# A change to a kernel

A Trainium2 kernel in raw Bass. Each change is traced through the code before it is run; then its result is given, and at the end why.

## The inputs

From the reference program:

~~~python
kernel_name = 'mk_dlrm_tower_d1_rec_r8_4526d2'
~~~

The reference program's inputs, by name, type and shape:

~~~text
dense_ctx: float32 [512, 16]
ids: int32 [512, 32]
tbl_0: float32 [1250, 32]
tbl_1: float32 [1250, 32]
tbl_2: float32 [1250, 32]
tbl_3: float32 [125000, 32]
tbl_4: float32 [12500, 32]
tbl_5: float32 [1250, 32]
tbl_6: float32 [1000, 32]
tbl_7: float32 [12500, 32]
tbl_8: float32 [1250, 32]
tbl_9: float32 [1000, 32]
tbl_10: float32 [1250, 32]
tbl_11: float32 [125000, 32]
tbl_12: float32 [125000, 32]
tbl_13: float32 [1250, 32]
tbl_14: float32 [1250, 32]
tbl_15: float32 [1000, 32]
tbl_16: float32 [125000, 32]
tbl_17: float32 [125000, 32]
tbl_18: float32 [1250, 32]
tbl_19: float32 [1000, 32]
tbl_20: float32 [1250, 32]
tbl_21: float32 [1000, 32]
tbl_22: float32 [1000, 32]
tbl_23: float32 [12500, 32]
tbl_24: float32 [125000, 32]
tbl_25: float32 [1250, 32]
tbl_26: float32 [12500, 32]
tbl_27: float32 [1250, 32]
tbl_28: float32 [125000, 32]
tbl_29: float32 [1000, 32]
tbl_30: float32 [1000, 32]
tbl_31: float32 [1250, 32]
W_top1: float32 [272, 512]
b_top1: float32 [512]
W_top2: float32 [512, 256]
b_top2: float32 [256]
W_top3: float32 [256, 1]
L0_rec_filter_0: float32 [1, 1024, 128]
L0_rec_filter_1: float32 [1, 4096, 128]
~~~

## The kernel

This version passes the check below.

~~~python
import numpy as np
import concourse.bass as bass
from concourse import mybir
from contextlib import ExitStack
P = 128
BATCH, FIELDS, COLS, FEATS = 512, 32, 32, 128
BT = BATCH // P
J = 4
UPT = COLS // J
UNITS = BT * UPT
W = J * P
REP = P // FIELDS
CHUNKS = (FIELDS // 2) // REP
LAST = CHUNKS
PARTS = [(0, 2), (2, CHUNKS), (LAST, LAST + 1)]
LOADS = [3, 2, 1]
SPLIT = PARTS[0][1]
HB = 4
SPT = FIELDS // HB
STEPS = J * SPT
SUMS = 2
YB = 6
TR = 2 * J
OWNERS = ["SVSVSVSV", "SVSSVSSV"]
OWNER = "".join(OWNERS[j // 2] for j in range(J))
ROWS = max(o.count("S") for o in OWNERS) * HB
MLP1, MLP2, DENSE = 512, 256, 16
MLP_TILES = [(0, BT - 1), (BT - 1, BT)]
AT_PERMUTE, AT_TRANSPOSE, AT_EVACUATE = 1, 5, 7
AT_PRODUCT = [0, 8, 9]
AT_LAYER1 = [10, 12, 14, 19, 22]
AT_Z_HI, AT_Z_LO = 1, 4
AT_HI5, AT_LO5, AT_HI, AT_LO, AT_Z1 = 11, 15, 21, 23, 25
AT_FINISH = [15, 24, 27]
EARLY = UPT - 2
GATHERS = [8, 6, 6, 6, 6, 0, 0, 0]
MAC0, SCALED0, SUMS0, FINISHED0 = YB * HB, YB * SUMS, TR, 1
def steps_of(who, q):
    if q < 0:
        return -sum(OWNER[i % STEPS] == who for i in range(q + 1, 0))
    return sum(OWNER[i % STEPS] == who for i in range(q + 1))
MACS_PU = HB * steps_of("V", STEPS - 1)
SCALED_PU = SUMS * steps_of("S", STEPS - 1)
def tree(n):
    sizes = []
    while n > 2:
        sizes.append((n, n // 2))
        n -= n // 2
    return sizes
TREES = [tree(o.count("S") * HB - SUMS) for o in OWNERS]
LEVELS_PU = sum(len(x) for x in TREES)
def bank_before(q):
    n = UPT * STEPS
    return q - YB if q >= YB else max(x for x in range(n - YB, n) if x % YB == q) - n
def tower(nc, ids, tables, w1a, w1b, w1s, f1, eye, dense_t, wt1, bt1, wt2, bt2, wt3, out):
    f32, f32r, i32 = mybir.dt.float32, mybir.dt.float32r, mybir.dt.int32
    ALU, ACT, AX = mybir.AluOpType, mybir.ActivationFunctionType, mybir.AxisListType
    ctx = ExitStack()
    with ctx:
        def sb(name, shape, dt=f32):
            return ctx.enter_context(nc.sbuf_tensor(name, shape, dt))
        def sem(name):
            return ctx.enter_context(nc.semaphore(name))
        ids_all = sb("ids_all", [P, BT, FIELDS], i32)
        ids_next = sb("ids_next", [P, FIELDS], i32)
        rows = sb("rows", [P, FIELDS, COLS])
        x = sb("x", [P, UPT, J, FIELDS])
        ident = sb("ident", [P, P])
        xt = sb("xt", [P, P])
        xt_dram = nc.dram_tensor("xt_dram", (2 * FIELDS, J, P), f32, kind="Internal").ap()
        f0 = sb("f0", [P, CHUNKS, FEATS])
        f0s = sb("f0s", [P, FEATS])
        f0p = sb("f0p", [P, FEATS], f32r)
        a_rows = sb("a_rows", [P, W])
        b_rows = sb("b_rows", [P, CHUNKS + 1, W])
        z = sb("z", [P, CHUNKS + 1, W])
        f0_hi = sb("f0_hi", [P, SPLIT, FEATS], f32r)
        f0_lo = sb("f0_lo", [P, SPLIT, FEATS], f32r)
        z_hi = sb("z_hi", [P, SPLIT, W], f32r)
        z_lo = sb("z_lo", [P, SPLIT, W], f32r)
        zp = sb("zp", [P, W], f32r)
        f1_hi = sb("f1_hi", [P, FIELDS * FEATS], f32r)
        f1_lo = sb("f1_lo", [P, FIELDS * FEATS], f32r)
        cur_hi = sb("cur_hi", [P, 2, W], f32r)
        cur_lo = sb("cur_lo", [P, 2, W], f32r)
        acc = sb("acc", [P, 2, SUMS, J, FEATS])
        scaled = sb("scaled", [P, TR, ROWS, FEATS])
        sums = sb("sums", [P, 2, J, FEATS])
        total = sb("total", [P, J, FEATS])
        scratch = scaled[:, :, :, :].rearrange("p t r n -> p (t r n)")
        f1_raw = scratch[:, 0:FIELDS * FEATS]
        fa, fb = [scratch[:, (FIELDS + o * CHUNKS) * FEATS:(FIELDS + (o + 1) * CHUNKS) * FEATS]
                  .rearrange("p (c n) -> p c n", n=FEATS) for o in range(2)]
        z1 = sb("z1", [P, J, P])
        z2 = sb("z2", [P, J, FEATS])
        z1_all = sb("z1_all", [P, BT * P])
        z2_all = sb("z2_all", [P, BT + 1, FEATS])
        z2_t = sb("z2_t", [P, BATCH])
        dense_sb = sb("dense_sb", [DENSE, BATCH])
        wt1_sb = sb("wt1_sb", [P, 2, MLP1])
        wt1_d = sb("wt1_d", [DENSE, MLP1])
        wt2_sb = sb("wt2_sb", [P, MLP1 // P, MLP2])
        wt3_sb = sb("wt3_sb", [P, MLP2 // P])
        bt1_sb = sb("bt1_sb", [P, MLP1 // P])
        bt2_sb = sb("bt2_sb", [P, MLP2 // P])
        h1_size, h2_size = MLP1 // P * BATCH, MLP2 // P * BATCH
        h1 = scratch[:, 0:h1_size].rearrange("p (k b) -> p k b", b=BATCH)
        h2 = scratch[:, h1_size:h1_size + h2_size].rearrange("p (k b) -> p k b", b=BATCH)
        y_row = scratch[0:1, h1_size + h2_size:h1_size + h2_size + BATCH]
        y_ps = [ctx.enter_context(nc.psum_tensor(f"y_ps{i}", [P, HB, FEATS], f32)) for i in range(YB)]
        cur_ps = ctx.enter_context(nc.psum_tensor("cur_ps", [P, W], f32))
        xt_ps = ctx.enter_context(nc.psum_tensor("xt_ps", [P, W], f32))
        def mlp_ps(g, bank, shared_bank, m):
            lo_t, hi_t = MLP_TILES[g]
            flat = y_ps[bank + m if g == 0 else shared_bank][:, :, :].rearrange("p h n -> p (h n)")
            return flat[:, 0:(hi_t - lo_t) * P] if g == 0 else flat[:, m * P:(m + 1) * P]
        def h1_ps(g, m):
            return mlp_ps(g, 0, 0, m)
        def h2_ps(g, m):
            return mlp_ps(g, MLP1 // P, 1, m)
        ids_in = sem("ids_in")
        eye_in = sem("eye_in")
        f0_in = sem("f0_in")
        f1_in = sem("f1_in")
        mlp_in = sem("mlp_in")
        f0_folded = sem("f0_folded")
        f0_parted = sem("f0_parted")
        f1_hi_done = sem("f1_hi_done")
        f1_split = sem("f1_split")
        ids_staged = sem("ids_staged")
        gathered = sem("gathered")
        permuted = sem("permuted")
        transposed = sem("transposed")
        xt_ready = sem("xt_ready")
        xt_stored = sem("xt_stored")
        ab_loaded = [sem(f"ab{part}_loaded") for part in range(len(PARTS))]
        products = sem("products")
        f0_split = sem("f0_split")
        z_hi_done = sem("z_hi_done")
        z_lo_done = sem("z_lo_done")
        hi5_done = sem("hi5_done")
        lo5_done = sem("lo5_done")
        cur_done = sem("cur_done")
        hi_done = sem("hi_done")
        lo_done = sem("lo_done")
        z1_added = sem("z1_added")
        z1_reduced = sem("z1_reduced")
        y_ready = sem("y_ready")
        macs = sem("macs")
        scaled_done = sem("scaled_done")
        pool_chain = sem("pool_chain")
        sums_done = sem("sums_done")
        finish_chain = sem("finish_chain")
        finished = sem("finished")
        z2_reduced = sem("z2_reduced")
        cleared = sem("cleared")
        z2t_ready = sem("z2t_ready")
        z2t_copied = sem("z2t_copied")
        h1_ready = sem("h1_ready")
        h1_done = sem("h1_done")
        h2_ready = sem("h2_ready")
        h2_done = sem("h2_done")
        row_ready = sem("row_ready")
        row_copied = sem("row_copied")
        out_stored = sem("out_stored")
        block = ctx.enter_context(nc.Block())
        def batch_tiles(engine, body):
            with engine.Fori(0, BT - 1) as t:
                body(t, False)
            body(BT - 1, True)
        @block.sync
        def _(sp):
            sp.dma_start(ids_all[:, :, :], ids.rearrange("(t p) f -> p t f", p=P)).then_inc(ids_in, 16)
            sp.dma_start(ident[:, :], eye).then_inc(eye_in, 16)
            sp.dma_start(fa[:, :, :], w1a).then_inc(f0_in, 16)
            sp.dma_start(fb[:, :, :], w1b).then_inc(f0_in, 16)
            sp.dma_start(f0s[:, :], w1s).then_inc(f0_in, 16)
            sp.dma_start(f1_raw.rearrange("m (h n) -> m h n", n=FEATS),
                         f1.rearrange("(h m) n -> m h n", m=FEATS)).then_inc(f1_in, 16)
            sp.dma_start(wt1_sb[:, :, :], wt1[0:2 * P, :].rearrange("(k p) n -> p k n", p=P)).then_inc(mlp_in, 16)
            sp.dma_start(wt1_d[:, :], wt1[2 * P:2 * P + DENSE, :]).then_inc(mlp_in, 16)
            sp.dma_start(wt2_sb[:, :, :], wt2.rearrange("(k p) n -> p k n", p=P)).then_inc(mlp_in, 16)
            sp.dma_start(wt3_sb[:, :], wt3).then_inc(mlp_in, 16)
            sp.dma_start(bt1_sb[:, :], bt1).then_inc(mlp_in, 16)
            sp.dma_start(bt2_sb[:, :], bt2).then_inc(mlp_in, 16)
            sp.dma_start(dense_sb[:, :], dense_t).then_inc(mlp_in, 16)
            def spread(unit):
                first = isinstance(unit, int)
                here, stored, made, *read = [v if first else sp.to_reg(v) for v in (
                    unit + 1, unit * 32 + 32, unit * len(PARTS), *(unit * (16 * n) for n in LOADS))]
                if not first:
                    for part in range(len(PARTS)):
                        sp.wait_ge(ab_loaded[part], read[part])
                sp.wait_ge(xt_ready, here)
                for half in range(2):
                    dst = xt_dram[half * FIELDS:(half + 1) * FIELDS, :, :]
                    sp.dma_start(bass.AP(dst.tensor, dst.offset, [[P, J], [W, FIELDS], [1, P]]),
                                 xt[:, :]).then_inc(xt_stored, 16)
                if not first:
                    sp.wait_ge(products, made)
                def bring(dst, field, turn, part):
                    src = xt_dram[field:field + FIELDS, :, :]
                    sp.dma_start(dst, bass.AP(src.tensor, src.offset, [[turn * W, REP], [W, FIELDS], [1, W]])
                                 ).then_inc(ab_loaded[part], 16)
                sp.wait_ge(xt_stored, stored)
                bring(a_rows[:, :], 0, 0, 0)
                for part, (lo_c, hi_c) in enumerate(PARTS):
                    for c in range(lo_c, hi_c):
                        bring(b_rows[:, c, :], REP * c, 0 if c == LAST else 1, part)
            spread(0)
            with sp.Fori(1, UNITS) as unit:
                spread(unit)
            sp.wait_ge(row_copied, 1)
            sp.dma_start(out.rearrange("b o -> o b"), y_row).then_inc(out_stored, 16)
            sp.wait_ge(out_stored, 16)
        @block.gpsimd
        def _(pool):
            def gather(h, ids_tile):
                pool.indirect_dma_start(
                    out=rows[:, h, :], out_offset=None, in_=tables[h],
                    in_offset=bass.IndirectOffsetOnAxis(ap=ids_tile[:, h:h + 1], axis=0)).then_inc(gathered, 16)
            pool.wait_ge(ids_in, 16)
            for h in range(FIELDS):
                gather(h, ids_all[:, 0, :])
            nc.gpsimd.memset(sums[:, 1, :, :], 0.0).then_inc(sums_done, SUMS0)
            def add_up(unit, u, pair, staged=None):
                if staged is not None:
                    pool.wait_ge(ids_staged, staged)
                last_step = (u * J + 2 * pair + 2) * SPT - 1
                pool.wait_ge(scaled_done, (unit - u) * SCALED_PU + (SCALED0 + SUMS * steps_of("S", last_step)))
                first = (u % 2) * J + 2 * pair
                t = scaled[:, first:first + 2, SUMS:ROWS, :]
                level = sum(len(x) for x in TREES[:pair])
                for n, half in TREES[pair]:
                    nc.gpsimd.tensor_tensor(t[:, :, 0:half, :], t[:, :, 0:half, :], t[:, :, n - half:n, :],
                                            ALU.add).then_inc(pool_chain, 1)
                    level += 1
                    pool.wait_ge(pool_chain, unit * LEVELS_PU + level)
                if pair == 0:
                    pool.wait_ge(finished, unit + 1)
                nc.gpsimd.tensor_tensor(sums[:, u % 2, 2 * pair:2 * pair + 2, :], t[:, :, 0, :], t[:, :, 1, :],
                                        ALU.add).then_inc(sums_done, 2)
            def body(t, last):
                h = 0
                for u in range(UPT):
                    unit = t * UPT + u
                    if u == 0 and not last:
                        pool.wait_ge(permuted, t * 2 + 2)
                        nc.gpsimd.tensor_copy(ids_next[:, :], ids_all[:, t + 1, :]).then_inc(ids_staged, 1)
                    for pair in range(2):
                        add_up(unit, u, pair, t + 1 if u == 0 and pair == 0 and not last else None)
                        if not last:
                            for _ in range(GATHERS[u] // 2):
                                gather(h, ids_next)
                                h += 1
            batch_tiles(pool, body)
        @block.tensor
        def _(pe):
            def transpose(unit, dg, need):
                pe.wait_ge(permuted, need)
                if not isinstance(unit, int) or unit > 0:
                    pe.wait_ge(xt_ready, unit)
                nc.tensor.transpose(xt_ps[:, 0:P], x[:, dg, :, :], ident[:, :]).then_inc(transposed, 1)
            def layer1(unit, c, first=False):
                if c == 0 and not first:
                    pe.wait_ge(z1_added, unit)
                    pe.wait_ge(lo_done, unit)
                    pe.wait_ge(hi_done, unit)
                if c < SPLIT:
                    pe.wait_ge(z_lo_done, unit + 1)
                    nc.tensor.matmul(cur_ps[:, :], f0_hi[:, c, :], z_hi[:, c, :], start=(c == 0), stop=False)
                    nc.tensor.matmul(cur_ps[:, :], f0_lo[:, c, :], z_hi[:, c, :], start=False, stop=False)
                    nc.tensor.matmul(cur_ps[:, :], f0_hi[:, c, :], z_lo[:, c, :], start=False, stop=False)
                elif c < CHUNKS:
                    pe.wait_ge(products, unit * len(PARTS) + (c // 2 + 1))
                    nc.tensor.matmul(cur_ps[:, :], f0[:, c, :], z[:, c, :], start=False, stop=False)
                else:
                    pe.wait_ge(lo5_done, unit + 1)
                    nc.tensor.matmul(cur_ps[:, :], f0p[:, :], zp[:, :], start=False, stop=True).then_inc(cur_done, 1)
            pe.wait_ge(eye_in, 16)
            transpose(0, 0, 1)
            transpose(1, 1, 1)
            pe.wait_ge(f0_split, 2)
            pe.wait_ge(f0_parted, 3)
            for c in range(CHUNKS + 1):
                layer1(0, c, first=True)
            pe.wait_ge(f1_split, 1)
            def body(t, last):
                for u in range(UPT):
                    unit = t * UPT + u
                    look, look2 = not (last and u == UPT - 1), not (last and u >= UPT - 2)
                    for q in range(STEPS):
                        j, c = q // SPT, q % SPT
                        step = u * STEPS + q
                        if look2 and q == AT_TRANSPOSE:
                            dg = (u + 2) % UPT
                            transpose(unit + 2, dg, t * 2 + (3 if u + 2 >= UPT else 1 if dg < EARLY else 2))
                        if look and q in AT_LAYER1:
                            layer1(unit + 1, AT_LAYER1.index(q))
                        if q == 0:
                            pe.wait_ge(hi_done, unit + 1)
                            pe.wait_ge(lo_done, unit + 1)
                        before = bank_before(step)
                        if OWNER[before % STEPS] == "V":
                            pe.wait_ge(macs, t * (UPT * MACS_PU) + (MAC0 + HB * steps_of("V", before)))
                        else:
                            pe.wait_ge(scaled_done, t * (UPT * SCALED_PU) + (SCALED0 + SUMS * steps_of("S", before)))
                        bank = y_ps[step % YB][:, :, :].rearrange("p h n -> p (h n)")
                        cols = slice(c * W, (c + 1) * W)
                        hi = cur_hi[:, u % 2, j * P:(j + 1) * P]
                        lo = cur_lo[:, u % 2, j * P:(j + 1) * P]
                        nc.tensor.matmul(bank, hi, f1_hi[:, cols], start=True, stop=False)
                        nc.tensor.matmul(bank, hi, f1_lo[:, cols], start=False, stop=False)
                        nc.tensor.matmul(bank, lo, f1_hi[:, cols], start=False, stop=True).then_inc(y_ready, 1)
            batch_tiles(pe, body)
            pe.wait_ge(mlp_in, 16 * 7)
            pe.wait_ge(macs, MAC0 + UNITS * MACS_PU)
            pe.wait_ge(scaled_done, SCALED0 + UNITS * SCALED_PU)
            pe.wait_ge(z1_reduced, BT)
            pe.wait_ge(xt_ready, UNITS)
            for g, (lo_t, hi_t) in enumerate(MLP_TILES):
                b = slice(lo_t * P, hi_t * P)
                if g == 1:
                    pe.wait_ge(z2t_copied, 1)
                    pe.wait_ge(h1_done, MLP1 // P)
                    pe.wait_ge(h2_done, MLP2 // P)
                pe.wait_ge(z2_reduced, hi_t + 1)
                for t in range(lo_t, hi_t):
                    last = nc.tensor.transpose(xt_ps[:, t * P:(t + 1) * P], z2_all[:, t + 1, :], ident[:, :])
                last.then_inc(z2t_ready, 1)
                for m in range(MLP1 // P):
                    cols = slice(m * P, (m + 1) * P)
                    if g == 0:
                        nc.tensor.matmul(h1_ps(g, m), wt1_sb[:, 0, cols], z1_all[:, b], start=True, stop=False)
                        nc.tensor.matmul(h1_ps(g, m), wt1_d[:, cols], dense_sb[:, b], start=False, stop=False)
                for m in range(MLP1 // P):
                    cols = slice(m * P, (m + 1) * P)
                    if g == 1:
                        nc.tensor.matmul(h1_ps(g, m), wt1_sb[:, 0, cols], z1_all[:, b], start=True, stop=False)
                        nc.tensor.matmul(h1_ps(g, m), wt1_d[:, cols], dense_sb[:, b], start=False, stop=False)
                    if m == 0:
                        pe.wait_ge(z2t_copied, g + 1)
                    nc.tensor.matmul(h1_ps(g, m), wt1_sb[:, 1, cols], z2_t[:, b], start=False,
                                     stop=True).then_inc(h1_ready, 1)
                for m in range(MLP2 // P):
                    for k in range(MLP1 // P):
                        pe.wait_ge(h1_done, g * (MLP1 // P) + k + 1)
                        last = nc.tensor.matmul(h2_ps(g, m), wt2_sb[:, k, m * P:(m + 1) * P], h1[:, k, b],
                                                start=(k == 0), stop=(k == MLP1 // P - 1))
                    last.then_inc(h2_ready, 1)
                for k in range(MLP2 // P):
                    pe.wait_ge(h2_done, g * (MLP2 // P) + k + 1)
                    last = nc.tensor.matmul(cur_ps[0:1, b], wt3_sb[:, k:k + 1], h2[:, k, b],
                                            start=(k == 0), stop=(k == MLP2 // P - 1))
                last.then_inc(row_ready, 1)
        @block.scalar
        def _(act):
            def evacuate(unit, first=False):
                act.wait_ge(transposed, unit + 1)
                if not first:
                    act.wait_ge(xt_stored, unit * 32)
                nc.scalar.copy(xt[:, :], xt_ps[:, 0:P]).then_inc(xt_ready, 1)
            def z_high(unit):
                act.wait_ge(products, unit * len(PARTS) + 1)
                nc.scalar.copy(z_hi[:, :, :], z[:, 0:SPLIT, :]).then_inc(z_hi_done, 1)
            def hi5(unit):
                act.wait_ge(products, unit * len(PARTS) + len(PARTS))
                nc.scalar.copy(zp[:, :], z[:, LAST, :]).then_inc(hi5_done, 1)
            def hi(unit, parity):
                act.wait_ge(cur_done, unit + 1)
                nc.scalar.activation(cur_hi[:, parity, :], cur_ps[:, :], ACT.Relu).then_inc(hi_done, 1)
            def permute(a, b):
                nc.scalar.copy(x[:, a:b, :, :].rearrange("p g j h -> p (g j) h"),
                               rows[:, :, a * J:b * J].rearrange("p h d -> p d h")).then_inc(permuted, 1)
            act.preload_act_table(ACT.Relu)
            act.sem_inc(scaled_done, SCALED0)
            act.wait_ge(f1_in, 16)
            nc.scalar.copy(f1_hi[:, :], f1_raw).then_inc(f1_hi_done, 1)
            act.wait_ge(gathered, 16 * FIELDS)
            permute(0, EARLY)
            evacuate(0, first=True)
            evacuate(1)
            z_high(0)
            hi5(0)
            hi(0, 0)
            def body(t, last):
                for u in range(UPT):
                    unit = t * UPT + u
                    look, look2 = not (last and u == UPT - 1), not (last and u >= UPT - 2)
                    for q in range(STEPS):
                        j, c = q // SPT, q % SPT
                        step = u * STEPS + q
                        if u == EARLY and not last and q == AT_PERMUTE:
                            act.wait_ge(gathered, t * (16 * FIELDS) + 2 * 16 * FIELDS)
                            act.wait_ge(macs, unit * MACS_PU + MAC0)
                            act.wait_ge(scaled_done, unit * SCALED_PU + SCALED0)
                            permute(0, EARLY)
                        if u == 0 and q == AT_PERMUTE:
                            act.wait_ge(macs, unit * MACS_PU + MAC0)
                            act.wait_ge(scaled_done, unit * SCALED_PU + SCALED0)
                            permute(EARLY, UPT)
                        if look2 and q == AT_EVACUATE:
                            evacuate(unit + 2)
                        if look and q == AT_Z_HI:
                            z_high(unit + 1)
                        if look and q == AT_HI5:
                            hi5(unit + 1)
                        if look and q == AT_HI:
                            hi(unit + 1, (u + 1) % 2)
                        if OWNER[q] != "S":
                            continue
                        if c == 0:
                            act.wait_ge(sums_done, unit * J + (j + 1))
                        act.wait_ge(y_ready, t * (UPT * STEPS) + (step + 1))
                        row = HB * OWNER[j * SPT:q].count("S")
                        for r in range(HB):
                            h = c * HB + r
                            mul = nc.scalar.mul(scaled[:, (u % 2) * J + j, row + r, :],
                                                y_ps[step % YB][:, r, :], x[:, u, j, h:h + 1])
                            if (r + 1) % (HB // SUMS) == 0:
                                mul.then_inc(scaled_done, 1)
            batch_tiles(act, body)
            for g, (lo_t, hi_t) in enumerate(MLP_TILES):
                b = slice(lo_t * P, hi_t * P)
                act.wait_ge(z2t_ready, g + 1)
                nc.scalar.copy(z2_t[:, b], xt_ps[:, b]).then_inc(z2t_copied, 1)
                for m in range(MLP1 // P):
                    act.wait_ge(h1_ready, g * (MLP1 // P) + m + 1 if g == 0 else (g + 1) * (MLP1 // P))
                    nc.scalar.activation(h1[:, m, b], h1_ps(g, m), ACT.Relu,
                                         bias=bt1_sb[:, m:m + 1]).then_inc(h1_done, 1)
                for m in range(MLP2 // P):
                    act.wait_ge(h2_ready, g * (MLP2 // P) + m + 1 if g == 0 else (g + 1) * (MLP2 // P))
                    nc.scalar.activation(h2[:, m, b], h2_ps(g, m), ACT.Relu,
                                         bias=bt2_sb[:, m:m + 1]).then_inc(h2_done, 1)
            act.wait_ge(row_ready, 2)
            nc.scalar.copy(y_row, cur_ps[0:1, :]).then_inc(row_copied, 1)
        @block.vector
        def _(dve):
            def product(unit, part):
                n = 16 * LOADS[part]
                chunks = slice(*PARTS[part])
                dve.wait_ge(ab_loaded[part], unit * n + n)
                a = a_rows[:, :]
                a = bass.AP(a.tensor, a.offset, [list(a.ap[0]), [0, chunks.stop - chunks.start], [1, W]])
                nc.vector.tensor_tensor(z[:, chunks, :], a, b_rows[:, chunks, :], ALU.mult).then_inc(products, 1)
            def z_low(unit):
                dve.wait_ge(z_hi_done, unit + 1)
                nc.vector.tensor_tensor(z_lo[:, :, :], z[:, 0:SPLIT, :], z_hi[:, :, :].bitcast(f32),
                                        ALU.subtract).then_inc(z_lo_done, 1)
            def lo5(unit):
                half = slice(P // 2, P)
                dve.wait_ge(hi5_done, unit + 1)
                nc.vector.tensor_tensor(zp[half, :], z[half, LAST, :], zp[half, :].bitcast(f32),
                                        ALU.subtract).then_inc(lo5_done, 1)
            def lo(unit, parity):
                dve.wait_ge(hi_done, unit + 1)
                nc.vector.scalar_tensor_tensor(cur_lo[:, parity, :], cur_ps[:, :], 0.0,
                                               cur_hi[:, parity, :].bitcast(f32), ALU.max,
                                               ALU.subtract).then_inc(lo_done, 1)
            def add_z1(unit, u, t):
                flat = z1[:, :, :].rearrange("p j b -> p (j b)")
                if u == 0:
                    nc.vector.tensor_scalar(flat, cur_ps[:, :], 0.0, None, ALU.max).then_inc(z1_added, 1)
                else:
                    dve.wait_ge(z1_added, unit)
                    nc.vector.scalar_tensor_tensor(flat, cur_ps[:, :], 0.0, flat, ALU.max, ALU.add).then_inc(z1_added, 1)
                if u == UPT - 1:
                    dve.wait_ge(z1_added, unit + 1)
                    nc.vector.tensor_reduce(z1_all[:, bass.ts(t, P)], z1[:, :, :].rearrange("p j b -> p b j"),
                                            AX.X, ALU.add).then_inc(z1_reduced, 1)
            def finish(unit, parity, u, part):
                if part == 0:
                    dve.wait_ge(macs, (unit + 1) * MACS_PU + MAC0)
                    nc.vector.tensor_tensor(total[:, :, :], acc[:, parity, 0, :, :], acc[:, parity, 1, :, :],
                                            ALU.add).then_inc(finish_chain, 1)
                elif part == 1:
                    dve.wait_ge(sums_done, (unit + 1) * J + SUMS0)
                    dve.wait_ge(finish_chain, (unit + 1) * 2 + 1)
                    nc.vector.tensor_tensor(total[:, :, :], total[:, :, :], sums[:, parity, :, :],
                                            ALU.add).then_inc(finish_chain, 1)
                elif part == 2:
                    dve.wait_ge(finish_chain, (unit + 1) * 2 + 2)
                    if u == 0:
                        nc.vector.tensor_scalar(z2[:, :, :], total[:, :, :], 0.0, None, ALU.max).then_inc(finished, 1)
                    else:
                        dve.wait_ge(finished, (unit + 1) + FINISHED0)
                        nc.vector.scalar_tensor_tensor(z2[:, :, :], total[:, :, :], 0.0, z2[:, :, :],
                                                       ALU.max, ALU.add).then_inc(finished, 1)
            def reduce_z2(unit, slot):
                dve.wait_ge(finished, (unit + 1) + (FINISHED0 + 1))
                nc.vector.tensor_reduce(z2_all[:, slot, :], z2[:, :, :].rearrange("p j n -> p n j"),
                                        AX.X, ALU.add).then_inc(z2_reduced, 1)
            nc.vector.memset(acc[:, 1, :, :, :], 0.0).then_inc(macs, MAC0)
            nc.vector.memset(z2[:, :, :], 0.0).then_inc(finished, FINISHED0)
            dve.wait_ge(f0_in, 48)
            nc.vector.tensor_tensor(f0[:, :, :], fa[:, :, :], fb[:, :, :], ALU.add).then_inc(f0_folded, 1)
            nc.vector.tensor_copy(f0p[:, :], f0s[:, :]).then_inc(f0_parted, 1)
            dve.wait_ge(f0_folded, 1)
            nc.vector.tensor_copy(f0[0:FIELDS, 0, :], fa[0:FIELDS, 0, :]).then_inc(f0_folded, 1)
            dve.wait_ge(f0_parted, 1)
            for g in (1, 3):
                part = slice(g * FIELDS, (g + 1) * FIELDS)
                nc.vector.tensor_tensor(f0p[part, :], f0s[part, :], f0p[part, :].bitcast(f32),
                                        ALU.subtract).then_inc(f0_parted, 1)
            dve.wait_ge(f0_folded, 2)
            nc.vector.tensor_copy(f0_hi[:, :, :], f0[:, 0:SPLIT, :]).then_inc(f0_split, 1)
            dve.wait_ge(f0_split, 1)
            nc.vector.tensor_tensor(f0_lo[:, :, :], f0[:, 0:SPLIT, :], f0_hi[:, :, :].bitcast(f32),
                                    ALU.subtract).then_inc(f0_split, 1)
            dve.wait_ge(f1_hi_done, 1)
            nc.vector.tensor_tensor(f1_lo[:, :], f1_raw, f1_hi[:, :].bitcast(f32), ALU.subtract).then_inc(f1_split, 1)
            for part in range(len(PARTS)):
                product(0, part)
                if part == 0:
                    z_low(0)
            lo5(0)
            lo(0, 0)
            add_z1(0, 0, 0)
            def body(t, last):
                for u in range(UPT):
                    unit = t * UPT + u
                    look, look2 = not (last and u == UPT - 1), not (last and u >= UPT - 2)
                    for q in range(STEPS):
                        j, c = q // SPT, q % SPT
                        step = u * STEPS + q
                        if q in AT_FINISH:
                            finish(unit - 1, (u + 1) % 2, (u - 1) % UPT, AT_FINISH.index(q))
                        if u == 0 and q == AT_FINISH[-1]:
                            reduce_z2(unit - 1, t)
                        if look and q in AT_PRODUCT:
                            product(unit + 1, AT_PRODUCT.index(q))
                        if look and q == AT_Z_LO:
                            z_low(unit + 1)
                        if look and q == AT_LO5:
                            lo5(unit + 1)
                        if look and q == AT_LO:
                            lo(unit + 1, (u + 1) % 2)
                        if look and q == AT_Z1:
                            add_z1(unit + 1, (u + 1) % UPT, t)
                        if q == 0:
                            dve.wait_ge(finished, unit + 1)
                        if OWNER[q] != "V":
                            continue
                        start = "V" not in OWNER[j * SPT:q]
                        if start:
                            dve.wait_ge(scaled_done, t * (UPT * SCALED_PU)
                                        + (SCALED0 + SUMS * steps_of("S", u * STEPS + j * SPT - 1) + 1))
                        dve.wait_ge(y_ready, t * (UPT * STEPS) + (step + 1))
                        for r in range(HB):
                            h = c * HB + r
                            a = acc[:, u % 2, r % SUMS, j, :]
                            begun = scaled[:, (u % 2) * J + j, r, :] if start and r < SUMS else a
                            if not (start and r < SUMS):
                                dve.wait_ge(macs, t * (UPT * MACS_PU)
                                            + (MAC0 + HB * steps_of("V", step - 1) + r - SUMS + 1))
                            nc.vector.scalar_tensor_tensor(a, y_ps[step % YB][:, r, :], x[:, u, j, h:h + 1], begun,
                                                           ALU.mult, ALU.add).then_inc(macs, 1)
            batch_tiles(dve, body)
            for part in range(3):
                finish(UNITS - 1, (UNITS - 1) % 2, UPT - 1, part)
            reduce_z2(UNITS - 1, BT)
def kernel(**inputs):
    import numpy as _np
    import concourse.bacc as _bacc
    from concourse import mybir as _mybir
    from concourse.bass_utils import run_bass_kernel_spmd as _run
    nc = _bacc.Bacc("TRN2", target_bir_lowering=False, num_devices=1)
    arrays = {}
    def put(name, a):
        a = _np.ascontiguousarray(a)
        arrays[name] = a
        return nc.dram_tensor(name, a.shape, _mybir.dt.from_np(a.dtype), kind="ExternalInput").ap()
    i = _np.arange(FIELDS)
    s = REP * _np.arange(CHUNKS)[None, :, None] + _np.arange(REP)[:, None, None]
    k = (i[None, None, :] + s) % FIELDS
    pair_a = (i * FIELDS + k).transpose(0, 2, 1).reshape(P, CHUNKS)
    pair_b = (k * FIELDS + i).transpose(0, 2, 1).reshape(P, CHUNKS)
    pair_s = _np.tile(i * FIELDS + (i + FIELDS // 2) % FIELDS, REP)
    filter_0 = _np.asarray(inputs["L0_rec_filter_0"])[0]
    args = [
        put("ids", inputs["ids"]),
        [put(f"tbl_{h}", inputs[f"tbl_{h}"]) for h in range(FIELDS)],
        put("w1a", filter_0[pair_a]),
        put("w1b", filter_0[pair_b]),
        put("w1s", filter_0[pair_s]),
        put("f1", _np.asarray(inputs["L0_rec_filter_1"])[0]),
        put("eye", _np.eye(P, dtype=_np.float32)),
        put("dense_t", _np.asarray(inputs["dense_ctx"]).T),
        put("wt1", inputs["W_top1"]),
        put("bt1", _np.asarray(inputs["b_top1"]).reshape(MLP1 // P, P).T),
        put("wt2", inputs["W_top2"]),
        put("bt2", _np.asarray(inputs["b_top2"]).reshape(MLP2 // P, P).T),
        put("wt3", _np.asarray(inputs["W_top3"]).reshape(MLP2 // P, P).T),
    ]
    out = nc.dram_tensor("out", (BATCH, 1), _mybir.dt.float32, kind="ExternalOutput").ap()
    tower(nc, *args, out)
    r = _run(nc, [arrays], core_ids=[0])
    return r.results[0]["out"]
~~~

## The check

Each version is built for the chip and then run in the instruction-level simulator with its race detector on. The run must end, and the outputs must be finite and agree with the reference within bounds. A version can fail by a data race, a semaphore race, a deadlock, NaN or inf, wrong values, a read of memory that it has not written, or a refusal by the build. The simulator fills memory that was never written with NaN and refuses most reads of bytes that still belong to an earlier tile.

## Change 1, to the kernel above

~~~diff
--- before.py
+++ after.py
@@ -14,7 +14,9 @@
 LAST = CHUNKS
 PARTS = [(0, 2), (2, CHUNKS), (LAST, LAST + 1)]
 LOADS = [3, 2, 1]
-SPLIT = PARTS[0][1]
+SPLIT_PART = 1
+SPLIT = slice(*PARTS[SPLIT_PART])
+NSPLIT = SPLIT.stop - SPLIT.start
 HB = 4
 SPT = FIELDS // HB
 STEPS = J * SPT
@@ -27,11 +29,11 @@
 MLP1, MLP2, DENSE = 512, 256, 16
 MLP_TILES = [(0, BT - 1), (BT - 1, BT)]
 AT_PERMUTE, AT_TRANSPOSE, AT_EVACUATE = 1, 5, 7
-AT_PRODUCT = [0, 8, 9]
-AT_LAYER1 = [10, 12, 14, 19, 22]
-AT_Z_HI, AT_Z_LO = 1, 4
-AT_HI5, AT_LO5, AT_HI, AT_LO, AT_Z1 = 11, 15, 21, 23, 25
-AT_FINISH = [15, 24, 27]
+AT_PRODUCT = [2, 5, 9]
+AT_LAYER1 = [9, 11, 15, 19, 20]
+AT_Z_HI, AT_Z_LO = 8, 9
+AT_HI5, AT_LO5, AT_HI, AT_LO, AT_Z1 = 16, 16, 21, 24, 22
+AT_FINISH = [24, 27, 31]
 EARLY = UPT - 2
 GATHERS = [8, 6, 6, 6, 6, 0, 0, 0]
 MAC0, SCALED0, SUMS0, FINISHED0 = YB * HB, YB * SUMS, TR, 1
@@ -74,10 +76,10 @@
         a_rows = sb("a_rows", [P, W])
         b_rows = sb("b_rows", [P, CHUNKS + 1, W])
         z = sb("z", [P, CHUNKS + 1, W])
-        f0_hi = sb("f0_hi", [P, SPLIT, FEATS], f32r)
-        f0_lo = sb("f0_lo", [P, SPLIT, FEATS], f32r)
-        z_hi = sb("z_hi", [P, SPLIT, W], f32r)
-        z_lo = sb("z_lo", [P, SPLIT, W], f32r)
+        f0_hi = sb("f0_hi", [P, NSPLIT, FEATS], f32r)
+        f0_lo = sb("f0_lo", [P, NSPLIT, FEATS], f32r)
+        z_hi = sb("z_hi", [P, NSPLIT, W], f32r)
+        z_lo = sb("z_lo", [P, NSPLIT, W], f32r)
         zp = sb("zp", [P, W], f32r)
         f1_hi = sb("f1_hi", [P, FIELDS * FEATS], f32r)
         f1_lo = sb("f1_lo", [P, FIELDS * FEATS], f32r)
@@ -266,14 +268,15 @@
                     pe.wait_ge(z1_added, unit)
                     pe.wait_ge(lo_done, unit)
                     pe.wait_ge(hi_done, unit)
-                if c < SPLIT:
+                if c < SPLIT.start:
+                    pe.wait_ge(products, unit * len(PARTS) + 1)
+                    nc.tensor.matmul(cur_ps[:, :], f0[:, c, :], z[:, c, :], start=(c == 0), stop=False)
+                elif c < SPLIT.stop:
+                    k = c - SPLIT.start
                     pe.wait_ge(z_lo_done, unit + 1)
-                    nc.tensor.matmul(cur_ps[:, :], f0_hi[:, c, :], z_hi[:, c, :], start=(c == 0), stop=False)
-                    nc.tensor.matmul(cur_ps[:, :], f0_lo[:, c, :], z_hi[:, c, :], start=False, stop=False)
-                    nc.tensor.matmul(cur_ps[:, :], f0_hi[:, c, :], z_lo[:, c, :], start=False, stop=False)
-                elif c < CHUNKS:
-                    pe.wait_ge(products, unit * len(PARTS) + (c // 2 + 1))
-                    nc.tensor.matmul(cur_ps[:, :], f0[:, c, :], z[:, c, :], start=False, stop=False)
+                    nc.tensor.matmul(cur_ps[:, :], f0_hi[:, k, :], z_hi[:, k, :], start=False, stop=False)
+                    nc.tensor.matmul(cur_ps[:, :], f0_lo[:, k, :], z_hi[:, k, :], start=False, stop=False)
+                    nc.tensor.matmul(cur_ps[:, :], f0_hi[:, k, :], z_lo[:, k, :], start=False, stop=False)
                 else:
                     pe.wait_ge(lo5_done, unit + 1)
                     nc.tensor.matmul(cur_ps[:, :], f0p[:, :], zp[:, :], start=False, stop=True).then_inc(cur_done, 1)
@@ -361,8 +364,8 @@
                     act.wait_ge(xt_stored, unit * 32)
                 nc.scalar.copy(xt[:, :], xt_ps[:, 0:P]).then_inc(xt_ready, 1)
             def z_high(unit):
-                act.wait_ge(products, unit * len(PARTS) + 1)
-                nc.scalar.copy(z_hi[:, :, :], z[:, 0:SPLIT, :]).then_inc(z_hi_done, 1)
+                act.wait_ge(products, unit * len(PARTS) + (SPLIT_PART + 1))
+                nc.scalar.copy(z_hi[:, :, :], z[:, SPLIT, :]).then_inc(z_hi_done, 1)
             def hi5(unit):
                 act.wait_ge(products, unit * len(PARTS) + len(PARTS))
                 nc.scalar.copy(zp[:, :], z[:, LAST, :]).then_inc(hi5_done, 1)
@@ -445,7 +448,7 @@
                 nc.vector.tensor_tensor(z[:, chunks, :], a, b_rows[:, chunks, :], ALU.mult).then_inc(products, 1)
             def z_low(unit):
                 dve.wait_ge(z_hi_done, unit + 1)
-                nc.vector.tensor_tensor(z_lo[:, :, :], z[:, 0:SPLIT, :], z_hi[:, :, :].bitcast(f32),
+                nc.vector.tensor_tensor(z_lo[:, :, :], z[:, SPLIT, :], z_hi[:, :, :].bitcast(f32),
                                         ALU.subtract).then_inc(z_lo_done, 1)
             def lo5(unit):
                 half = slice(P // 2, P)
@@ -503,16 +506,15 @@
                 nc.vector.tensor_tensor(f0p[part, :], f0s[part, :], f0p[part, :].bitcast(f32),
                                         ALU.subtract).then_inc(f0_parted, 1)
             dve.wait_ge(f0_folded, 2)
-            nc.vector.tensor_copy(f0_hi[:, :, :], f0[:, 0:SPLIT, :]).then_inc(f0_split, 1)
+            nc.vector.tensor_copy(f0_hi[:, :, :], f0[:, SPLIT, :]).then_inc(f0_split, 1)
             dve.wait_ge(f0_split, 1)
-            nc.vector.tensor_tensor(f0_lo[:, :, :], f0[:, 0:SPLIT, :], f0_hi[:, :, :].bitcast(f32),
+            nc.vector.tensor_tensor(f0_lo[:, :, :], f0[:, SPLIT, :], f0_hi[:, :, :].bitcast(f32),
                                     ALU.subtract).then_inc(f0_split, 1)
             dve.wait_ge(f1_hi_done, 1)
             nc.vector.tensor_tensor(f1_lo[:, :], f1_raw, f1_hi[:, :].bitcast(f32), ALU.subtract).then_inc(f1_split, 1)
             for part in range(len(PARTS)):
                 product(0, part)
-                if part == 0:
-                    z_low(0)
+            z_low(0)
             lo5(0)
             lo(0, 0)
             add_z1(0, 0, 0)
~~~

### Trace

1. The diff in order.
 - Constants: `SPLIT` becomes `slice(2, 4)`, since FIELDS=32 gives REP=4 and CHUNKS=4. `NSPLIT`=2.
 - Schedule: every `AT_*` position for products, layer 1, z splits, hi/lo/z1 and finish moves.
 - Buffers: `f0_hi`, `f0_lo`, `z_hi`, `z_lo` use NSPLIT, which is still 2, so no bytes are added.
 - `layer1`: chunks 0-1 become plain fp32 from `f0`, `z`; chunks 2-3 become the three-matmul split, indexed by k.
 - `z_high` waits for product 2 of a unit; `z_low` and the `f0` splits read chunks 2-3.
 - Prologue: `z_low(0)` follows all three products.

2. Are the new fp32 operands written before layer 1 reads them? PE waits `f0_split` 2 and `f0_parted` 3. DVE makes the first `f0_split` only after `f0_folded` 2, hence after both the fold and the 32-partition patch of chunk 0. For z, chunks 0 and 1 wait `products >= unit*3+1`, which part 0 (0,2) supplies. Chunk 0 carries `start=True`; all later matmuls carry `start=False`. The split chunks use k=0,1 within two slots. These reads are supplied.

3. Can a new product overwrite z while PE still reads it? `product(unit+1, 0)` runs at q=2 of iteration unit; the last PE reader is layer 1 of unit. In the preceding iteration (the prologue for unit 0), `lo(unit)` waited `hi_done`, and `hi(unit)` waited `cur_done`, set by the closing matmul. The Trainium skill says matmuls complete in program order, so all five chunks are read. That chain also releases `z_hi`, `z_lo` and `zp`.

4. Do the z stages wait in a circle? DVE makes parts at q=2, 5, 9. ACT's `z_high` at q=8 needs `(unit+1)*3+2`, made at DVE q=5. DVE's `z_low` at q=9 needs ACT q=8. PE chunks 0,1 at q=9,11 need product 1; chunk 2 at q=15 needs z_lo from q=9. ACT hi5 at q=16 needs the third product from q=9; DVE lo5 at q=16 needs hi5, which ACT issues ahead of its own step 16. PE's last chunk at q=20 needs lo5. ACT hi at q=21 needs that, DVE lo at q=24 needs hi. Everything points backwards. In the prologue, ACT `z_high(0)` needs 2 and hi5 needs 3, and DVE issues all three products before waiting on `z_hi_done`.

5. Does the late finish starve anyone? For iteration 0, finish(-1) runs at q=24, 27, 31: macs needs MAC0=24, sums_done needs 8, finish_chain needs 1 then 2, finished needs 1. All are met by the memsets and its own increments. `reduce_z2(-1)` at q=31 needs `finished` 2, produced just before. For iteration 1, q=0 needs `finished` 2, already issued. A middle unit n uses sums_done 4n+8, which Pool reaches after `add_up(n-1)`. Pool itself asks `finished >= n+1`, made by finish(n-2) at q=31 of iteration n-1. ACT of unit n at j=0 asks sums_done 4n+1, reached at `add_up(n-2)` pair 0. Pool never needs the finish that is waiting for it. The last finish follows the loop. `total`, `acc` and `sums` reuse remain covered by the `finished` waits.

6. `AT_Z1`=22 now precedes `AT_LO`=24. Does `add_z1(unit+1)` read `cur_ps` before layer 1 is complete? It has no `cur_done` or `hi_done` wait; for u=0 the matching branch has no wait at all, otherwise only `z1_added`. The old order put `lo` with its `hi_done` wait at 23, ahead of 25. In the new order the nearest earlier wait is at an owned step. Steps 16-23 have owners "SVSSVSSV", so q=20 belongs to V, and DVE waits `y_ready >= t*256+step+1` there. PE issues chunk LAST at q=20 before the step-20 matmuls that make that increment. In-order PE completion therefore makes the sums complete. The values are right.

7. What about ACT on the same bank? `cur_ps` is [128, 512] fp32: 2048 bytes, one whole bank over all four quadrants. ACT's `hi(unit+1)` at q=21 waits `cur_done` and reads all of it with Relu. DVE's `add_z1(unit+1)` at q=22 also reads all of it. Between q=20 and q=22 DVE has no owned step (21 and 22 are S), no `hi_done` wait and no `scaled_done` wait that implies ACT passed q=21. At iteration 0, DVE finishes the four macs of step 20 and starts the read; ACT starts its read once `cur_done` is 2 and its step 19 is done. Both are released around the completion of PE's step-20 work, so overlap is likely.

8. Is a read against a read harmless? The Trainium skill says the PSUM conflict is per bank and quadrant and includes ScalarE read against VectorE read, raising an error and returning wrong data to colliding readers. Before the change, `lo` waiting on `hi_done` ordered ACT's read before both DVE reads. That order is gone for `add_z1`; `lo` at q=24 still has it. The prologue keeps `lo(0,0)` then `add_z1(0,0,0)`, so unit 0 is clean and unit 1 is the first exposed.

9. Does the next writer wait for all readers? Layer 1 chunk 0 waits `z1_added`, `lo_done` and `hi_done`, so PE's writes come after all three reads. Within a batch tile `z1` itself is ordered by `z1_added`, and for u+1=7 the reduction waits `unit+1` in its own numbering. Those close.

10. Weighing: supply, reuse, counts and waits all close, and numerics should hold, since fp32 replaces the split on two chunks and the same three-product form moves to the other two. The one open place is the unordered ACT and DVE reads of the `cur_ps` bank, q=21 against q=22, from unit 1 onward. The forecast is a PSUM bank conflict, with the reservation that a detector counting only pairs with a write would let the version pass.

Verdict before the run: it fails with a data race (chance of passing: 45 in 100).

### Result

The version failed with a data race.

~~~text
PsumBankConflict: PSUM bank conflict (core 0): DVE READ(cur_ps) and the earlier Activation READ(cur_ps) both use PSUM bank 6, partitions 0-31, and nothing orders them: the earlier instruction is Activation instruction #56 and engine DVE is only synchronized with Activation instructions through #45.
Prior Instruction I-4027 : ACT Activation wait:S[cur_done]>=R[Activation_tmp_3953] out=[dt.float32r@cur_hi_set+512:[[1024, 128], [1, 512]]] in=[dt.float32@cur_ps_set:[[512, 128], [1, 512]], 0, 1, 0] func=ActivationFunctionType.Relu  update:S[hi_done]++1
Current Instruction I-6309 : DVE TensorScalarPtr wait:S[z1_added]>=R[DVE_tmp_6094] out=[dt.float32@z1_set:[[512, 128], [1, 512]]] in=[dt.float32@cur_ps_set:[[512, 128], [1, 512]], 0, dt.float32@z1_set:[[512, 128], [1, 512]]] op0=AluOpType.max reverse0=False op1=AluOpType.add reverse1=False apply_transpose=False is_tensor_scalar_addr=False is_scalar_tensor_tensor=True is_tensor_tensor_scan=False negate_second_output=False  update:S[z1_added]++1
~~~

## Trying a fix

Step 7 of the trace found this: Activation I-4027 is `hi` and DVE I-6309 is the `else` branch of `add_z1`, both reading `cur_ps`, bank 6. The message's wait, `z1_added`, says nothing of that read. Both branches need `hi_done`; the new positions can stay.

~~~diff
--- before.py
+++ after.py
@@ -463,4 +463,5 @@
             def add_z1(unit, u, t):
                 flat = z1[:, :, :].rearrange("p j b -> p (j b)")
+                dve.wait_ge(hi_done, unit + 1)
                 if u == 0:
                     nc.vector.tensor_scalar(flat, cur_ps[:, :], 0.0, None, ALU.max).then_inc(z1_added, 1)
~~~

Each `add_z1` now starts after ACT's `hi` of the same unit, and `lo` follows on the same engine, so `cur_ps` has one reader at a time. No cycle appears: `hi` at 21 needs PE's last chunk at 20, which needs `lo5` at 16, all before DVE reaches 22. The remaining risk is a second fault among the other moved positions, though their counts close. Chance of passing: 88 in 100.

The patched version passed the check.

The run confirms that the added wait clears the reported conflict and exposes no second fault; the patched version was not run on a chip. The patch cures the fault. It ends the unsafe overlap of DVE's `add_z1` read with ACT's `hi`, and every line of the change stays. It also holds DVE's step 23 until `hi` is done, since that step follows `add_z1` on the same engine and comes before the `hi_done` wait of `lo` at 24. In the prologue `lo(0, 0)` comes before `add_z1`, not after it as the try says of each unit, and it already waited on `hi_done`, so the wait is redundant there.

## Why change 1 failed

The deciding rule, in the message and on the Trainium skill's PSUM page, is that two engines may not use one bank and quadrant unordered, reads included. That page reports errors and mostly wrong data when such reads overlap, so a chip run could be harmed (not run). Before the change, `lo` at 23 preceded `add_z1` at 25 on DVE, so its `hi_done` wait covered both reads.

The trace in hindsight. The forecast was right. Step 7 decided it, with step 8 supplying the read-against-read rule and the lost `hi_done` order. One sentence of step 1 is false: not every listed position moves. The third product stays at 9, the fourth layer 1 chunk at 19 and `AT_HI` at 21; the forecast does not rest on it, since step 7 uses 21 for `hi`. The reservation in step 10, "a detector counting only pairs with a write", is settled: this checker reports two reads. The patched version keeps the split on chunks 2-3 and the plain fp32 matmul on chunks 0-1, so the check's bounds accept that precision, as step 10 expected.

To carry over. When a change moves one PSUM access ahead of another on the same engine, check whether the access it passed carried the only wait ordering both against another engine's access to that bank and quadrant, reads included.
